# A change to a kernel

A Trainium2 kernel in raw Bass. Each change is traced through the code before it is run; then its result is given, and at the end why.

## The inputs

From the reference program:

~~~python
kernel_name = 'mk_dlrm_tower_d1_rec_r8_2b36f3'
~~~

The reference program's inputs, by name, type and shape:

~~~text
dense_ctx: float32 [2048, 16]
ids: int32 [2048, 16]
tbl_0: float32 [1250, 256]
tbl_1: float32 [12500, 256]
tbl_2: float32 [1000, 256]
tbl_3: float32 [12500, 256]
tbl_4: float32 [1250, 256]
tbl_5: float32 [1250, 256]
tbl_6: float32 [12500, 256]
tbl_7: float32 [12500, 256]
tbl_8: float32 [1000, 256]
tbl_9: float32 [12500, 256]
tbl_10: float32 [1250, 256]
tbl_11: float32 [12500, 256]
tbl_12: float32 [1250, 256]
tbl_13: float32 [12500, 256]
tbl_14: float32 [1000, 256]
tbl_15: float32 [1000, 256]
W_top1: float32 [64, 512]
b_top1: float32 [512]
W_top2: float32 [512, 256]
b_top2: float32 [256]
W_top3: float32 [256, 1]
L0_rec_Ws: float32 [3, 16, 256]
L0_rec_bs: float32 [3, 16]
~~~

## The kernel

This version passes the check below.

~~~python
from contextlib import ExitStack
import numpy as np
import concourse.bass as bass
from concourse import mybir
FP32 = mybir.dt.float32
INT32 = mybir.dt.int32
UINT32 = mybir.dt.uint32
ALU = mybir.AluOpType
ACT = mybir.ActivationFunctionType
AX = mybir.AxisListType
VOCABS = [1250, 12500, 1000, 12500, 1250, 1250, 12500, 12500, 1000, 12500, 1250, 12500, 1250, 12500, 1000, 1000]
P = 128
BATCH = 2048
F = 16
E = 256
LAYERS = 3
EC = E // P
ROWS = P // F
TILES = BATCH // ROWS
QUAD = 4
QUADS = TILES // QUAD
GROUP = 16
SLOTS = GROUP // QUAD
GROUPS = TILES // GROUP
BLOCKS = QUAD * EC * ROWS
WRAP = F + F // 2
SHIFTS = F // 2
PAIRS = SHIFTS * F + F // 2
PAIR_TILES = 2
HALVES = QUAD // PAIR_TILES
LAG1 = SLOTS + 3
LAG2 = 3 * SLOTS + 2
DENSE = 16
HID1, HID2 = 512, 256
COLS = ROWS * GROUP
H1 = HID1 // P
H2 = HID2 // P
RELUS0 = QUAD + 1
POOL_BLOCKS = {q: 8 if q < LAG1 + 1 or q > QUADS - SLOTS else 4 for q in [*range(1, LAG2 + 1), *range(QUADS - SLOTS + 1, QUADS)]}
VECTOR_QUADS = ((58, 61), (51, 53, 55, 57, 59, 62))
def others(k, q):
    return q - len([v for v in VECTOR_QUADS[k] if v < q]) if isinstance(q, int) else q
def pool_blocks(g, j):
    return POOL_BLOCKS.get(g * SLOTS + j, 0) if isinstance(g, int) else 0
def on_vector(k, q):
    return isinstance(q, int) and q in VECTOR_QUADS[k]
def at_least(eng, sem, value):
    if not isinstance(value, int) or value > 0:
        eng.wait_ge(sem, value)
def through(n):
    return min(n, GROUPS) if isinstance(n, int) else n
def exists(n, count):
    return not isinstance(n, int) or 0 <= n < count
def build(nc, tables, ids_t, id_top, id_base, w_cols, biases, ident, block_ones, own_field, ones,
          unpack_sel, dense_t, w_top1, b_top1, w_top2, b_top2, w_top3, y_out):
    ctx = ExitStack()
    with ctx:
        def sb(name, shape, dt=FP32):
            return ctx.enter_context(nc.sbuf_tensor(name, shape, dt))
        def ps(name, shape):
            return ctx.enter_context(nc.psum_tensor(name, shape, FP32))
        def sem(name):
            return ctx.enter_context(nc.semaphore(name))
        emb = sb("emb", [P, SLOTS, QUAD * E])
        emb_t = sb("emb_t", [P, SLOTS, BLOCKS * WRAP])
        prods = sb("prods", [P, 2, QUAD, EC * ROWS * PAIRS])
        relu0 = sb("relu0", [P, QUAD, PAIRS - F])
        own0 = sb("own0", [P, GROUP, F])
        own_sum0 = sb("own_sum0", [P, GROUP])
        proj = sb("proj", [P, TILES, 2, F])
        outer = sb("outer", [P, 2, 2, QUAD, F * F])
        z_all = sb("z_all", [P, LAYERS, TILES])
        z_diag = sb("z_diag", [P, 2, GROUP * F])
        z_rep = sb("z_rep", [P, 2, GROUP * F])
        ids_sb = sb("ids_sb", [P, TILES], INT32)
        rows_sb = sb("rows_sb", [P, TILES], INT32)
        rows_now = sb("rows_now", [P, GROUP], UINT32)
        id_lim = sb("id_lim", [P, 2], INT32)
        id_lim_f = sb("id_lim_f", [P, 2])
        w_sb = sb("w_sb", [P, LAYERS, EC, 2, 2 * F])
        bias_sb = sb("bias_sb", [P, LAYERS])
        ident_sb = sb("ident_sb", [P, P])
        ones_sb = sb("ones_sb", [P, P])
        own_sb = sb("own_sb", [P, F])
        unpack_sb = sb("unpack_sb", [P, LAYERS, ROWS, LAYERS * F])
        h0 = sb("h0", [LAYERS * F + DENSE, BATCH])
        w1_sb = sb("w1_sb", [LAYERS * F + DENSE, HID1])
        w2_sb = sb("w2_sb", [P, H1, HID2])
        w3_sb = sb("w3_sb", [P, H2])
        b_rows = sb("b_rows", [1, HID1 + HID2])
        one_row = sb("one_row", [1, COLS])
        h1 = sb("h1", [P, HID1 // P * COLS])
        h2 = sb("h2", [P, HID2 // P * COLS])
        y_sb = sb("y_sb", [1, BATCH])
        turn_ps = ps("turn_ps", [P, 2, QUAD * E])
        sum_ps = ps("sum_ps", [P, HALVES, 512])
        proj_ps = ps("proj_ps", [P, 512])
        rep_ps = ps("rep_ps", [P, 512])
        ids_in = sem("ids_in")
        consts_in = sem("consts_in")
        top_in = sem("top_in")
        dve_setup = sem("dve_setup")
        rows_ready = sem("rows_ready")
        rows_copied = sem("rows_copied")
        gathered = [sem(f"gathered{j}") for j in range(SLOTS)]
        turned = sem("turned")
        emb_t_ready = sem("emb_t_ready")
        prods_dve = sem("prods_dve")
        squares_ready = sem("squares_ready")
        prods_pool = sem("prods_pool")
        sums_done = sem("sums_done")
        relu0_ready = sem("relu0_ready")
        own_sum_ready = sem("own_sum_ready")
        proj_done = sem("proj_done")
        proj_ready = sem("proj_ready")
        z0_ready = sem("z0_ready")
        z_ready = [None, sem("z_ready1"), sem("z_ready2")]
        diag_ready = [sem(f"diag_ready{k}") for k in range(2)]
        rep_done = [sem(f"rep_done{k}") for k in range(2)]
        rep_ready = [sem(f"rep_ready{k}") for k in range(2)]
        outer_ready = [sem(f"outer_ready{k}") for k in range(2)]
        outer_vector = [sem(f"outer_vector{k}") for k in range(2)]
        relu_vector = [sem(f"relu_vector{k}") for k in range(2)]
        z_vector = [sem(f"z_vector{k}") for k in range(2)]
        unpacked = sem("unpacked")
        h0_ready = sem("h0_ready")
        h1_done = sem("h1_done")
        h1_ready = sem("h1_ready")
        h2_done = sem("h2_done")
        h2_ready = sem("h2_ready")
        y_done = sem("y_done")
        y_ready = sem("y_ready")
        y_stored = sem("y_stored")
        N_CONSTS = 6
        N_TOP = 7
        LAST = GROUPS + 6
        LOOP_FROM = 6
        def made(g, j):
            return 2 * (g * SLOTS + j + 1)
        def made_pool(g, j):
            return 2 * len([q for q in POOL_BLOCKS if q <= g * SLOTS + j])
        def before(g, j, by):
            return g + (j - by) // SLOTS, (j - by) % SLOTS
        def multiply(eng, j, b0, b1, own, done):
            x = emb_t[:, j, :].rearrange("p (n w) -> p n w", w=WRAP)[:, b0:b1, :]
            out = prods[:, j % 2, :, :].rearrange("p t (n k) -> p (t n) k", k=PAIRS)[:, b0:b1, :]
            step = [list(d) for d in x.ap]
            shifted = bass.AP(x.tensor, x.offset + 1, [step[0], step[1], [1, SHIFTS - 1], [1, F]])
            same = own[:, b0:b1, :]
            every = same[:, :, 0:F].rearrange("p n (u f) -> p n u f", u=1).broadcast_to([P, b1 - b0, SHIFTS - 1, F])
            eng.tensor_tensor(out[:, :, F:SHIFTS * F].rearrange("p n (s f) -> p n s f", f=F), every, shifted,
                              ALU.mult).then_inc(done, 1)
            eng.tensor_tensor(out[:, :, SHIFTS * F:], same[:, :, 0:F // 2], x[:, :, F // 2:F], ALU.mult).then_inc(done, 1)
        def quad_waits(eng, g, j):
            eng.wait_ge(emb_t_ready, 2 * (g * SLOTS + j + 1))
            at_least(eng, sums_done, HALVES * (g * SLOTS + j - 1))
        def outer_product(eng, k, g, j, out, done):
            q = g * SLOTS + j
            y = proj[:, bass.ds(q * QUAD, QUAD), k, :]
            y = y.rearrange("p t (f u) -> p t f u", u=1).broadcast_to([P, QUAD, F, F])
            z = z_rep[:, k, j * QUAD * F:(j + 1) * QUAD * F].rearrange("p (t u f) -> p t u f", u=1, f=F)
            z = z.broadcast_to([P, QUAD, F, F])
            eng.tensor_tensor(out.rearrange("p t (f g) -> p t f g", g=F), y, z, ALU.mult).then_inc(done, 1)
        def spread(eng, k, g):
            if exists(g, GROUPS):
                if k == 0:
                    eng.wait_ge(z0_ready, g + 1)
                else:
                    eng.wait_ge(z_ready[1], others(0, (g + 1) * SLOTS) * QUAD)
                    if isinstance(g, int):
                        at_least(eng, z_vector[0], (g + 1) * SLOTS - others(0, (g + 1) * SLOTS))
                at_least(eng, rep_ready[k], g)
                z = z_all[:, k, bass.ds(g * GROUP, GROUP)].rearrange("p (t u) -> p t u", u=1).broadcast_to([P, GROUP, F])
                m = own_sb[:].rearrange("p (u f) -> p u f", u=1).broadcast_to([P, GROUP, F])
                eng.tensor_tensor(z_diag[:, k, :].rearrange("p (t f) -> p t f", f=F), z, m, ALU.mult).then_inc(diag_ready[k], 1)
        def by_row(x, g):
            return x.rearrange("p (r t) -> p r t", r=ROWS)[:, :, bass.ds(g * GROUP, GROUP)]
        block = ctx.enter_context(nc.Block())
        @block.sync
        def _(sp):
            sp.dma_start(ids_sb[:], ids_t).then_inc(ids_in, 16)
            sp.dma_start(id_lim[:, 0:1], id_top).then_inc(ids_in, 16)
            sp.dma_start(id_lim[:, 1:2], id_base).then_inc(ids_in, 16)
            sp.dma_start(ident_sb[:], ident).then_inc(consts_in, 16)
            sp.dma_start(w_sb[:], w_cols).then_inc(consts_in, 16)
            sp.dma_start(bias_sb[:], biases).then_inc(consts_in, 16)
            sp.dma_start(ones_sb[:], block_ones).then_inc(consts_in, 16)
            sp.dma_start(own_sb[:], own_field).then_inc(consts_in, 16)
            sp.dma_start(unpack_sb[:], unpack_sel).then_inc(consts_in, 16)
            sp.dma_start(h0[LAYERS * F:, :], dense_t).then_inc(top_in, 16)
            sp.dma_start(w1_sb[:], w_top1).then_inc(top_in, 16)
            sp.dma_start(b_rows[:, 0:HID1], b_top1).then_inc(top_in, 16)
            sp.dma_start(w2_sb[:], w_top2).then_inc(top_in, 16)
            sp.dma_start(b_rows[:, HID1:], b_top2).then_inc(top_in, 16)
            sp.dma_start(w3_sb[:], w_top3).then_inc(top_in, 16)
            sp.dma_start(one_row[:], ones).then_inc(top_in, 16)
            sp.wait_ge(y_ready, GROUPS)
            sp.dma_start(y_out, y_sb[:]).then_inc(y_stored, 16)
            sp.wait_ge(y_stored, 16)
        @block.gpsimd
        def _(pool):
            pool.wait_ge(rows_ready, 1)
            def take_rows(g, j):
                if exists(g, GROUPS):
                    q = g * SLOTS + j
                    at_least(pool, turned, q - SLOTS + 1)
                    at_least(pool, gathered[j], g * QUAD * 16)
                    nc.gpsimd.tensor_copy(rows_now[:, j * QUAD:(j + 1) * QUAD],
                                          rows_sb[:, bass.ds(q * QUAD, QUAD)].bitcast(UINT32)).then_inc(rows_copied, 1)
            def rows_taken(g, j):
                if exists(g, GROUPS):
                    pool.wait_ge(rows_copied, g * SLOTS + j + 1)
            def gather(g, j):
                if exists(g, GROUPS):
                    for i in range(QUAD):
                        nc.gpsimd.indirect_dma_start(
                            out=emb[:, j, i * E:(i + 1) * E], out_offset=None, in_=tables,
                            in_offset=bass.IndirectOffsetOnAxis(ap=rows_now[:, j * QUAD + i:j * QUAD + i + 1], axis=0),
                        ).then_inc(gathered[j], 16)
            def products(g, j):
                if exists(g, GROUPS) and pool_blocks(g, j):
                    quad_waits(pool, g, j)
                    multiply(nc.gpsimd, j, BLOCKS - pool_blocks(g, j), BLOCKS, emb_t[:, j, :].rearrange("p (n w) -> p n w", w=WRAP), prods_pool)
            def outer_products(k, g, j):
                if exists(g, GROUPS) and not on_vector(k, g * SLOTS + j):
                    n = others(k, g * SLOTS + j)
                    pool.wait_ge(rep_ready[k], g + 1)
                    at_least(pool, z_ready[k + 1], QUAD * (n - 1))
                    outer_product(nc.gpsimd, k, g, j, outer[:, k, (n if isinstance(n, int) else j) % 2, :, :], outer_ready[k])
            def step(g):
                for j in range(SLOTS):
                    take_rows(g + 1, j)
                    rows_taken(g + 1, j)
                    g1, j1 = before(g, j, -1)
                    products(g1, j1)
                    outer_products(1, *before(g, j, LAG2))
                    gather(g + 1, j)
                    outer_products(0, *before(g, j, LAG1))
            for j in range(SLOTS):
                take_rows(0, j)
            rows_taken(0, SLOTS - 1)
            for j in range(SLOTS):
                gather(0, j)
            pool.wait_ge(consts_in, N_CONSTS * 16)
            products(0, 0)
            for g in range(LOOP_FROM):
                step(g)
            with pool.Fori(LOOP_FROM, GROUPS - 1) as g:
                step(g)
            for g in range(GROUPS - 1, LAST):
                step(g)
        @block.vector
        def _(dve):
            dve.wait_ge(ids_in, 3 * 16)
            nc.vector.tensor_copy(id_lim_f[:], id_lim[:]).then_inc(dve_setup, 1)
            dve.wait_ge(dve_setup, 1)
            nc.vector.tensor_scalar(rows_sb[:], ids_sb[:], 0.0, id_lim_f[:, 0:1], ALU.max, ALU.min).then_inc(dve_setup, 1)
            dve.wait_ge(dve_setup, 2)
            nc.vector.tensor_scalar(rows_sb[:], rows_sb[:], id_lim_f[:, 1:2], None, ALU.add).then_inc(rows_ready, 1)
            dve.wait_ge(consts_in, N_CONSTS * 16)
            def finish0(g):
                if exists(g, GROUPS):
                    dve.wait_ge(relu0_ready, RELUS0 * SLOTS * (g + 1))
                    nc.vector.tensor_reduce(own_sum0[:], own0[:], AX.X, ALU.add).then_inc(own_sum_ready, 1)
                    dve.wait_ge(own_sum_ready, g + 1)
                    z = z_all[:, 0, bass.ds(g * GROUP, GROUP)]
                    nc.vector.scalar_tensor_tensor(out=z, in0=z, scalar=2.0, in1=own_sum0[:],
                                                   op0=ALU.mult, op1=ALU.add).then_inc(z0_ready, 1)
            def products(g, j):
                if exists(g, GROUPS):
                    quad_waits(dve, g, j)
                    multiply(nc.vector, j, 0, BLOCKS - pool_blocks(g, j), turn_ps[:, j % 2, :].rearrange("p (n f) -> p n f", f=F), prods_dve)
            def whole_quad(k, g, j):
                if on_vector(k, g * SLOTS + j):
                    q = g * SLOTS + j
                    n = VECTOR_QUADS[k].index(q) + 1
                    x = prods[:, 0, 2 * k + n % 2, 0:QUAD * F * F].rearrange("p (t n) -> p t n", t=QUAD)
                    dve.wait_ge(sums_done, HALVES * SLOTS * GROUPS)
                    dve.wait_ge(rep_ready[k], g + 1)
                    outer_product(nc.vector, k, g, j, x, outer_vector[k])
                    dve.wait_ge(outer_vector[k], n)
                    nc.vector.tensor_scalar(x, x, bias_sb[:, k + 1:k + 2], 0.0, ALU.add, ALU.max).then_inc(relu_vector[k], 1)
                    dve.wait_ge(relu_vector[k], n)
                    nc.vector.tensor_reduce(z_all[:, k + 1, q * QUAD:(q + 1) * QUAD], x, AX.X, ALU.add).then_inc(z_vector[k], 1)
            def step(g):
                for j in range(SLOTS):
                    products(*before(g, j, -1))
                    if j == 0:
                        spread(nc.vector, 1, g - 3)
                        finish0(g - 1)
                    if j == 1:
                        spread(nc.vector, 0, g - 1)
                    if isinstance(g, int):
                        whole_quad(0, *before(g, j, LAG1))
                        whole_quad(1, *before(g, j, LAG2))
            products(0, 0)
            for g in range(LOOP_FROM):
                step(g)
            with dve.Fori(LOOP_FROM, GROUPS - 1) as g:
                step(g)
            for g in range(GROUPS - 1, LAST):
                step(g)
        @block.scalar
        def _(act):
            act.wait_ge(consts_in, N_CONSTS * 16)
            def take_turned(g, j):
                if exists(g, GROUPS):
                    q = g * SLOTS + j
                    act.wait_ge(turned, q + 1)
                    at_least(act, prods_dve, made(g - 1, j))
                    if pool_blocks(g - 1, j):
                        at_least(act, prods_pool, made_pool(g - 1, j))
                    at_least(act, proj_done, 2 * g - 1 + j // 2)
                    src = turn_ps[:, j % 2, :].rearrange("p (n f) -> p n f", f=F)
                    out = emb_t[:, j, :].rearrange("p (n w) -> p n w", w=WRAP)
                    nc.scalar.copy(out[:, :, 0:F], src).then_inc(emb_t_ready, 1)
                    nc.scalar.copy(out[:, :, F:WRAP], src[:, :, 0:F // 2]).then_inc(emb_t_ready, 1)
            def squares(g, j):
                if exists(g, GROUPS):
                    q = g * SLOTS + j
                    act.wait_ge(emb_t_ready, 2 * (q + 1))
                    at_least(act, sums_done, HALVES * (q - 1))
                    out = prods[:, j % 2, :, :].rearrange("p t (n k) -> p (t n) k", k=PAIRS)[:, :, 0:F]
                    nc.scalar.square(out, emb_t[:, j, :].rearrange("p (n w) -> p n w", w=WRAP)[:, :, 0:F]).then_inc(squares_ready, 1)
            def take_proj(g):
                if exists(g, GROUPS):
                    act.wait_ge(proj_done, 2 * g + 2)
                    nc.scalar.copy(proj[:, bass.ds(g * GROUP, GROUP), :, :],
                                   proj_ps[:].rearrange("p (k t f) -> p t k f", k=2, f=F)).then_inc(proj_ready, 1)
            def relu_pairs(g, j):
                if exists(g, GROUPS):
                    q = g * SLOTS + j
                    for i in range(QUAD):
                        h, t = i // PAIR_TILES, i % PAIR_TILES
                        act.wait_ge(sums_done, HALVES * q + h + 1)
                        nc.scalar.activation(relu0[:, i, :], sum_ps[:, h, t * PAIRS + F:(t + 1) * PAIRS], ACT.Relu,
                                             bias=bias_sb[:, 0:1], accum_out=z_all[:, 0, bass.ds(q * QUAD + i, 1)]).then_inc(relu0_ready, 1)
                    at_least(act, own_sum_ready, g)
                    own = sum_ps[:, :, 0:PAIR_TILES * PAIRS].rearrange("p h (t k) -> p h t k", k=PAIRS)[:, :, :, 0:F]
                    nc.scalar.activation(own0[:, j * QUAD:(j + 1) * QUAD, :].rearrange("p (h t) f -> p h t f", h=HALVES), own,
                                         ACT.Relu, bias=bias_sb[:, 0:1]).then_inc(relu0_ready, 1)
            def relu_outer(k, g, j):
                if exists(g, GROUPS) and not on_vector(k, g * SLOTS + j):
                    q = g * SLOTS + j
                    n = others(k, q)
                    act.wait_ge(outer_ready[k], n + 1)
                    for i in range(QUAD):
                        x = outer[:, k, (n if isinstance(n, int) else j) % 2, i, :]
                        nc.scalar.activation(x, x, ACT.Relu, bias=bias_sb[:, k + 1:k + 2],
                                             accum_out=z_all[:, k + 1, bass.ds(q * QUAD + i, 1)]).then_inc(z_ready[k + 1], 1)
            def take_rep(k, g):
                if exists(g, GROUPS):
                    act.wait_ge(rep_done[k], g + 1)
                    at_least(act, outer_ready[k], others(k, g * SLOTS))
                    if isinstance(g, int):
                        at_least(act, outer_vector[k], g * SLOTS - others(k, g * SLOTS))
                    nc.scalar.copy(z_rep[:, k, :], rep_ps[:, 0:GROUP * F]).then_inc(rep_ready[k], 1)
            def step(g):
                for j in range(SLOTS):
                    relu_pairs(*before(g, j, 1))
                    if j == 2:
                        take_rep(1, g - 3)
                    relu_outer(0, *before(g, j, LAG1 + 1))
                    if j == 0:
                        take_unpacked(g - 5)
                        relu_hidden2(g - 6)
                    if j == 1:
                        take_output(g - 6)
                        relu_hidden1(g - 5)
                    if j == 3:
                        take_proj(g)
                        take_rep(0, g - 1)
                    take_turned(*before(g, j, -2))
                    squares(*before(g, j, -1))
                    relu_outer(1, *before(g, j, LAG2 + 1))
            def take_unpacked(g):
                if exists(g, GROUPS):
                    act.wait_ge(unpacked, g + 1)
                    nc.scalar.copy(by_row(h0[0:LAYERS * F, :], g),
                                   rep_ps[0:LAYERS * F, 0:COLS].rearrange("p (r t) -> p r t", r=ROWS)).then_inc(h0_ready, 1)
            def relu_hidden1(g):
                if exists(g, GROUPS):
                    act.wait_ge(h1_done, g + 1)
                    nc.scalar.activation(h1[:], proj_ps[:, 0:H1 * COLS], ACT.Relu).then_inc(h1_ready, 1)
            def relu_hidden2(g):
                if exists(g, GROUPS):
                    act.wait_ge(h2_done, g + 1)
                    nc.scalar.activation(h2[:], proj_ps[:, 0:H2 * COLS], ACT.Relu).then_inc(h2_ready, 1)
            def take_output(g):
                if exists(g, GROUPS):
                    act.wait_ge(y_done, g + 1)
                    nc.scalar.copy(by_row(y_sb[:], g), rep_ps[0:1, 0:COLS].rearrange("p (r t) -> p r t", r=ROWS)).then_inc(y_ready, 1)
            take_turned(0, 0)
            take_turned(0, 1)
            squares(0, 0)
            step(0)
            act.wait_ge(top_in, N_TOP * 16)
            for g in range(1, LOOP_FROM):
                step(g)
            with act.Fori(LOOP_FROM, GROUPS - 1) as g:
                step(g)
            for g in range(GROUPS - 1, LAST):
                step(g)
        @block.tensor
        def _(pe):
            pe.wait_ge(consts_in, N_CONSTS * 16)
            def turn(g, j):
                if exists(g, GROUPS):
                    q = g * SLOTS + j
                    pe.wait_ge(gathered[j], (g + 1) * QUAD * 16)
                    at_least(pe, emb_t_ready, 2 * (q - 1))
                    at_least(pe, prods_dve, made(*before(g, j, 2)))
                    for i in range(QUAD * EC):
                        last = nc.tensor.transpose(turn_ps[:, j % 2, i * P:(i + 1) * P], emb[:, j, i * P:(i + 1) * P], ident_sb[:])
                    last.then_inc(turned, 1)
            def sum_pairs(g, j):
                if exists(g, GROUPS):
                    q = g * SLOTS + j
                    pe.wait_ge(squares_ready, q + 1)
                    pe.wait_ge(prods_dve, made(g, j))
                    if pool_blocks(g, j):
                        pe.wait_ge(prods_pool, made_pool(g, j))
                    for h in range(HALVES):
                        at_least(pe, relu0_ready, RELUS0 * q)
                        x = prods[:, j % 2, h * PAIR_TILES:(h + 1) * PAIR_TILES, :]
                        x = x.rearrange("p t (c r k) -> p c r t k", c=EC, r=ROWS)
                        for c in range(EC):
                            for odd in range(2):
                                for s in range(ROWS // 2):
                                    last = nc.tensor.matmul(
                                        sum_ps[s * 2 * F:(s + 1) * 2 * F, h, 0:PAIR_TILES * PAIRS], w_sb[:, 0, c, odd, :],
                                        x[:, c, 2 * s + odd, :, :], start=c == 0 and odd == 0, stop=c == EC - 1 and odd == 1)
                        last.then_inc(sums_done, 1)
            def project(g, half):
                if exists(g, GROUPS):
                    quads = SLOTS // 2
                    cols = quads * QUAD * F
                    pe.wait_ge(emb_t_ready, 2 * (g * SLOTS + (half + 1) * quads))
                    at_least(pe, proj_ready, g)
                    at_least(pe, h1_ready, g - 4)
                    x = emb_t[:, half * quads:(half + 1) * quads, :].rearrange("p q (t c r w) -> p c r (q t) w", t=QUAD, c=EC, r=ROWS)
                    for k in range(2):
                        out = proj_ps[:, (2 * k + half) * cols:(2 * k + half + 1) * cols]
                        for c in range(EC):
                            for odd in range(2):
                                for s in range(ROWS // 2):
                                    last = nc.tensor.matmul(out[s * 2 * F:(s + 1) * 2 * F, :], w_sb[:, k + 1, c, odd, :],
                                                            x[:, c, 2 * s + odd, :, 0:F],
                                                            start=c == 0 and odd == 0, stop=c == EC - 1 and odd == 1)
                    last.then_inc(proj_done, 1)
            def repeat_z(k, g):
                if exists(g, GROUPS):
                    pe.wait_ge(diag_ready[k], g + 1)
                    if k == 0:
                        at_least(pe, rep_ready[1], g - 1)
                    else:
                        pe.wait_ge(rep_ready[0], through(g + 2))
                        at_least(pe, y_ready, g - 2)
                    nc.tensor.matmul(rep_ps[:, 0:GROUP * F], ones_sb[:], z_diag[:, k, :], start=True, stop=True).then_inc(rep_done[k], 1)
            def step(g):
                for j in range(SLOTS):
                    turn(*before(g, j, -2))
                    sum_pairs(g, j)
                    if j == 1:
                        repeat_z(1, g - 3)
                        project(g, 0)
                    if j == 2:
                        repeat_z(0, g - 1)
                        project(g, 1)
                    if j == 3:
                        unpack(g - 4)
                        hidden2(g - 5)
                    if j == 0:
                        output(g - 6)
                        hidden1(g - 5)
            def unpack(g):
                if exists(g, GROUPS):
                    for k in range(1, LAYERS):
                        quads = others(k - 1, (g + 1) * SLOTS)
                        pe.wait_ge(z_ready[k], quads * QUAD)
                        if isinstance(g, int):
                            at_least(pe, z_vector[k - 1], (g + 1) * SLOTS - quads)
                    pe.wait_ge(rep_ready[0], through(g + 4))
                    pe.wait_ge(rep_ready[1], through(g + 2))
                    for r in range(ROWS):
                        for k in range(LAYERS):
                            last = nc.tensor.matmul(rep_ps[0:LAYERS * F, r * GROUP:(r + 1) * GROUP], unpack_sb[:, k, r, :],
                                                    z_all[:, k, bass.ds(g * GROUP, GROUP)], start=k == 0, stop=k == LAYERS - 1)
                    last.then_inc(unpacked, 1)
            def hidden1(g):
                if exists(g, GROUPS):
                    pe.wait_ge(h0_ready, g + 1)
                    at_least(pe, h2_ready, g)
                    for i in range(H1):
                        out = proj_ps[:, i * COLS:(i + 1) * COLS]
                        nc.tensor.matmul(out, w1_sb[:, i * P:(i + 1) * P], by_row(h0[:], g), start=True, stop=False)
                        last = nc.tensor.matmul(out, b_rows[:, i * P:(i + 1) * P], one_row[:], start=False, stop=True)
                    last.then_inc(h1_done, 1)
            def hidden2(g):
                if exists(g, GROUPS):
                    pe.wait_ge(h1_ready, g + 1)
                    pe.wait_ge(proj_ready, through(g + 6))
                    for i in range(H2):
                        out = proj_ps[:, i * COLS:(i + 1) * COLS]
                        for a in range(H1):
                            nc.tensor.matmul(out, w2_sb[:, a, i * P:(i + 1) * P], h1[:, a * COLS:(a + 1) * COLS],
                                             start=a == 0, stop=False)
                        last = nc.tensor.matmul(out, b_rows[:, HID1 + i * P:HID1 + (i + 1) * P], one_row[:], start=False, stop=True)
                    last.then_inc(h2_done, 1)
            def output(g):
                if exists(g, GROUPS):
                    pe.wait_ge(h2_ready, g + 1)
                    pe.wait_ge(h0_ready, through(g + 2))
                    for i in range(H2):
                        last = nc.tensor.matmul(rep_ps[0:1, 0:COLS], w3_sb[:, i:i + 1], h2[:, i * COLS:(i + 1) * COLS],
                                                start=i == 0, stop=i == H2 - 1)
                    last.then_inc(y_done, 1)
            turn(0, 0)
            turn(0, 1)
            step(0)
            pe.wait_ge(top_in, N_TOP * 16)
            for g in range(1, LOOP_FROM):
                step(g)
            with pe.Fori(LOOP_FROM, GROUPS - 1) as g:
                step(g)
            for g in range(GROUPS - 1, LAST):
                step(g)
def shape_constants():
    row_of = np.arange(P) // F
    unpack = np.zeros((ROWS, F, LAYERS, ROWS, LAYERS, F), np.float32)
    for r in range(ROWS):
        for k in range(LAYERS):
            unpack[r, range(F), k, r, k, range(F)] = 1.0
    return dict(
        id_top=np.tile(np.array(VOCABS, np.int32) - 1, ROWS).reshape(P, 1),
        id_base=np.tile(np.cumsum([0] + VOCABS[:-1]).astype(np.int32), ROWS).reshape(P, 1),
        ident=np.eye(P, dtype=np.float32), block_ones=(row_of[:, None] == row_of[None, :]).astype(np.float32),
        ones=np.ones((1, COLS), np.float32), own_field=np.tile(np.eye(F, dtype=np.float32), (ROWS, 1)),
        unpack_sel=unpack.reshape(P, LAYERS, ROWS, LAYERS * F))
def kernel(**inputs):
    import concourse.bacc as bacc
    from concourse.bass_utils import run_bass_kernel_spmd
    x = {name: np.asarray(a) for name, a in inputs.items()}
    ids = x["ids"].reshape(ROWS, TILES, F).transpose(0, 2, 1).reshape(P, TILES)
    w = x["L0_rec_Ws"].reshape(LAYERS, F, EC, P).transpose(3, 0, 2, 1)
    w_cols = np.zeros((P, LAYERS, EC, 2, 2 * F), w.dtype)
    w_cols[:, :, :, 0, :F] = w
    w_cols[:, :, :, 1, F:] = w
    const = shape_constants()
    arrays = {
        "tables": np.concatenate([x[f"tbl_{i}"] for i in range(F)], axis=0),
        "ids_t": ids, "id_top": const["id_top"], "id_base": const["id_base"],
        "w_cols": w_cols, "biases": np.tile(x["L0_rec_bs"].T, (ROWS, 1)),
        "ident": const["ident"], "block_ones": const["block_ones"], "own_field": const["own_field"],
        "ones": const["ones"], "unpack_sel": const["unpack_sel"], "dense_t": x["dense_ctx"].T,
        "w_top1": x["W_top1"], "b_top1": x["b_top1"].reshape(1, HID1),
        "w_top2": x["W_top2"].reshape(H1, P, HID2).transpose(1, 0, 2), "b_top2": x["b_top2"].reshape(1, HID2),
        "w_top3": x["W_top3"].reshape(H2, P).T,
    }
    arrays = {name: np.ascontiguousarray(a) for name, a in arrays.items()}
    nc = bacc.Bacc("TRN2", target_bir_lowering=False, num_devices=1)
    args = [nc.dram_tensor(name, a.shape, mybir.dt.from_np(a.dtype), kind="ExternalInput").ap() for name, a in arrays.items()]
    y = nc.dram_tensor("y", (1, BATCH), FP32, kind="ExternalOutput").ap()
    build(nc, *args, y)
    r = run_bass_kernel_spmd(nc, [arrays], core_ids=[0])
    return r.results[0]["y"].reshape(BATCH, 1)
~~~

## The check

Each version is built for the chip and then run in the instruction-level simulator with its race detector on. The run must end, and the outputs must be finite and agree with the reference within bounds. A version can fail by a data race, a semaphore race, a deadlock, NaN or inf, wrong values, a read of memory that it has not written, or a refusal by the build. The simulator fills memory that was never written with NaN and refuses most reads of bytes that still belong to an earlier tile.

## Change 1, to the kernel above

~~~diff
--- before.py
+++ after.py
@@ -399,8 +399,52 @@
                 step(g)
             with act.Fori(LOOP_FROM, GROUPS - 1) as g:
                 step(g)
-            for g in range(GROUPS - 1, LAST):
-                step(g)
+            step(GROUPS - 1)
+            def layer(k, *quads):
+                for q in quads:
+                    relu_outer(k, *divmod(q, SLOTS))
+            last = GROUPS - 1
+            relu_pairs(last, SLOTS - 1)
+            layer(0, 56)
+            layer(1, 49)
+            take_unpacked(last - 4)
+            relu_hidden2(last - 5)
+            layer(0, 57)
+            layer(1, 50)
+            take_output(last - 5)
+            relu_hidden1(last - 4)
+            take_rep(1, last - 2)
+            layer(0, 59)
+            take_rep(0, last)
+            layer(1, 52)
+            take_unpacked(last - 3)
+            relu_hidden2(last - 4)
+            layer(0, 60)
+            take_output(last - 4)
+            relu_hidden1(last - 3)
+            take_rep(1, last - 1)
+            layer(0, 62, 63)
+            layer(1, 54)
+            take_unpacked(last - 2)
+            relu_hidden2(last - 3)
+            layer(1, 56)
+            take_output(last - 3)
+            relu_hidden1(last - 2)
+            layer(1, 58)
+            take_rep(1, last)
+            layer(1, 60)
+            take_unpacked(last - 1)
+            relu_hidden2(last - 2)
+            layer(1, 61)
+            take_output(last - 2)
+            relu_hidden1(last - 1)
+            layer(1, 63)
+            relu_hidden2(last - 1)
+            take_output(last - 1)
+            take_unpacked(last)
+            relu_hidden1(last)
+            relu_hidden2(last)
+            take_output(last)
         @block.tensor
         def _(pe):
             pe.wait_ge(consts_in, N_CONSTS * 16)
@@ -507,10 +551,10 @@
                                              start=a == 0, stop=False)
                         last = nc.tensor.matmul(out, b_rows[:, HID1 + i * P:HID1 + (i + 1) * P], one_row[:], start=False, stop=True)
                     last.then_inc(h2_done, 1)
-            def output(g):
+            def output(g, ahead=2):
                 if exists(g, GROUPS):
                     pe.wait_ge(h2_ready, g + 1)
-                    pe.wait_ge(h0_ready, through(g + 2))
+                    pe.wait_ge(h0_ready, through(g + ahead))
                     for i in range(H2):
                         last = nc.tensor.matmul(rep_ps[0:1, 0:COLS], w3_sb[:, i:i + 1], h2[:, i * COLS:(i + 1) * COLS],
                                                 start=i == 0, stop=i == H2 - 1)
@@ -523,8 +567,18 @@
                 step(g)
             with pe.Fori(LOOP_FROM, GROUPS - 1) as g:
                 step(g)
-            for g in range(GROUPS - 1, LAST):
-                step(g)
+            for g in range(GROUPS - 1, GROUPS + 3):
+                step(g)
+            last = GROUPS - 1
+            output(last - 2)
+            hidden1(last - 1)
+            hidden2(last - 1)
+            output(last - 1, 1)
+            pe.wait_ge(y_ready, last)
+            unpack(last)
+            hidden1(last)
+            hidden2(last)
+            output(last, 1)
 def shape_constants():
     row_of = np.arange(P) // F
     unpack = np.zeros((ROWS, F, LAYERS, ROWS, LAYERS, F), np.float32)
~~~

### Trace

1. The diff, hunk by hunk.
 - Scalar tail: the steps g=15..21 become `step(GROUPS - 1)` plus a hand-written list. It touches, among others, z_all, z_rep, h0, h1, h2, y_sb, outer, reads of rep_ps and proj_ps, and the semaphores z_ready, rep_ready, h0_ready, h1_ready, h2_ready and y_ready.
 - `output(g, ahead=2)`: the h0_ready bound becomes a parameter.
 - Tensor tail: steps 15..18 stay. Steps 19..21 become output(13), hidden1(14), hidden2(14), output(14,1), a wait y_ready>=15, unpack(15), hidden1(15), hidden2(15), output(15,1).
 - No shape, buffer or semaphore is new.

2. Is any scalar call lost or doubled? After step(15), the work done covers pairs to q=62, outer0 to 55 (60+3-8), outer1 to 48 (60+3-15), unpacked 10, hidden2 9, output 9, hidden1 10, rep1 12 and rep0 14.
 - Remaining outer0 is 56..63 without vector quads 58 and 61. The list has 56,57,59,60,62,63.
 - Remaining outer1 is 49..63 without 51,53,55,57,59,62. The list has 49,50,52,54,56,58,60,61,63.
 - Unpacked 11..15, hidden2 10..15, output 10..15, hidden1 11..15, rep1 13..15, rep0 15 and pairs 63 each appear once and ascending. Counting waits keep their meaning.

3. Tensor calls. Step 18 ends with output(12), hidden1(13), repeat_z(1,15), unpack(14), hidden2(13). The tail supplies output 13..15, hidden1 14..15, hidden2 14..15 and unpack 15. Nothing is missing.

4. Can the new scalar order block? First stretch, after step(15).
 - relu_pairs(63) needs sums_done 127 then 128; sum_pairs(63) needs relu0_ready 315, given by pairs 62.
 - outer0 56 and outer1 49 come from Pool step 15 j3, needing rep_ready[0]>=15 and rep_ready[1]>=13, both met.
 - take_unpacked(11): unpack(11) needs rep_ready[0]>=15, rep_ready[1]>=13 and z_ready[2]>=192 (quad 47), all set in step 15.
 - relu_hidden2(10) needs hidden2(10): h1_ready 11, proj_ready 16. Met.

5. Second stretch.
 - Tensor step 16: output(10) needs h2_ready 11 and h0_ready 12, now given. take_output(10) and relu_hidden1(11) follow.
 - repeat_z(1,13) needs y_ready 11 and diag_ready[1] 14; spread(1,13) needs z_ready[1]>=224 (quad 55). Met.
 - take_rep(1,13) needs outer_ready[1]>=others(1,52)=51 (Pool quad 50) and outer_vector[1]>=1. Vector reaches quad 51 at step 16 j1, after spread(0,15) and whole_quad(0,58), which need only rep_ready[0]>=15 and pairs 63.
 - layer(0,59): Pool first does outer1 52 (rep_ready[1]>=14, given; z_ready[2]>=200), then outer0 59 with z_ready[1]>=228, quads to 56.
 - take_rep(0,15): repeat_z(0,15) needs rep_ready[1]>=14; outer_ready[0]>=59 is reached with quad 59; outer_vector[0]>=1. No cycle.

6. Middle stretch.
 - unpack(12) needs z_ready[2]>=204 (quad 50), z_vector[1]>=1, rep_ready[0]>=16, all earlier in the list.
 - layer(0,60) needs rep_ready[0]>=16. Met.
 - take_output(11) needs h0_ready 13 and h2_ready 12. Met.
 - take_rep(1,14): spread(1,14) needs z_ready[1]>=236, which quad 59 supplies; y_ready 12; outer_ready[1]>=53 (Pool quad 54, needing z_ready[2]>=204); outer_vector[1]>=3 (vector quad 55, after vector quad 0/61 with rep_ready[0]>=16).
 - layer(0,62,63): Pool does outer1 56 between them, needing rep_ready[1]>=15 and z_ready[2]>=208, i.e. quad 52. Both precede. Quad 63 needs z_ready[1]>=240, quad 60.
 - take_unpacked(13): z_ready[2]>=212 needs quad 54, placed just before it, and z_vector[1]>=3.

7. Late stretch.
 - take_output(12) needs h2_ready 13 and h0_ready 14. Met.
 - layer(1,58) needs z_ready[2]>=212. Met.
 - take_rep(1,15): y_ready 13; spread(1,15) needs z_ready[1]>=248 (62 quads) and z_vector[0]>=2; outer_ready[1]>=55; outer_vector[1]>=5 (vector quad 59, rep_ready[1]>=15). Met.
 - layer(1,60) needs rep_ready[1]>=16. unpack(14) needs z_ready[2]>=220, quad 58.
 - layer(1,61) needs z_ready[2]>=220; layer(1,63) needs >=224, quad 60.

8. End.
 - output(13) needs h2_ready 14 and h0_ready 15; take_output(13) follows. hidden1(14) feeds relu_hidden1(14), hidden2(14) feeds relu_hidden2(14).
 - output(14,1) asks h0_ready 15, not 16, so it does not wait for unpack(15), which comes later on the tensor queue. With the default `ahead=2` that order would have blocked.
 - take_output(14) raises y_ready to 15, freeing unpack(15): z_ready[2]>=232 (58 quads), z_vector[1]>=6 (quad 62, rep_ready[1]>=16). Then h0_ready 16, hidden1(15), hidden2(15), output(15,1), and y_ready 16 releases the store.

9. Is rep_ps ever overwritten before its read? unpack→output pairs wait on h0_ready, output→repeat_z(1) on y_ready, repeat_z→repeat_z/unpack on rep_ready.
 - New pair: output(14) directly after output(13), with no y_ready wait between. It waits h2_ready>=15. On the scalar queue `take_output(last - 2)` stands before `relu_hidden2(last - 1)`. The Trainium skill (TensorE: Matmul & The Clock Gate) states ScalarE is strict FIFO, and the passing unpack also leaned on z_ready implying an earlier take_output. The read is ordered.
 - output(14)→unpack(15): `pe.wait_ge(y_ready, last)` closes it.
 - unpack(15)→output(15): h0_ready 16.

10. Is proj_ps, h1 or h2 overwritten early?
 - hidden2(g) waits h1_ready g+1, so the bank has been read; hidden1(15) waits h2_ready>=15.
 - relu_hidden2(14) writes h2 after h2_done 15, and output(13) precedes hidden2(14) in the tensor order. The Trainium skill (the same page) says matmuls start and complete in program order.
 - relu_hidden1(15) waits h1_done 16, behind hidden2(14). Safe.

11. z_rep: each take_rep keeps its outer_ready and outer_vector waits. outer buffers: Pool's z_ready waits are unchanged and scalar quad order is ascending. The names `last` and `layer` are local integers and a helper; nested functions assign their own `last`. Operands are those of existing calls.

12. The forecast is a pass. The riskiest access is output(14) writing rep_ps after take_output(13), closed by h2_ready>=15 through scalar order. The remaining risk is a miscounted wait in the long tail, but none was found.

Verdict before the run: it passes the check (chance of passing: 91 in 100).

### Result

The version passed the check.

## Why change 1 passed

A near version deadlocked:

~~~text
DeadlockException: Deadlock detected!
simulate(): machine quiescent with 12 timeline(s) still parked — deadlock:
  Core 0: ACT waits for PE, PE waits for ACT.
  The program has branches, so an instruction said to be still to come may never run.
  Core 0: ACT is stuck at I-2624 (EventSemaphore, just before kernel.py:357): rep_done1 (Sem126) is 13 and must be >= 14. PE I-5127 (Matmult, kernel.py:503) would add 1, but PE is stuck at it; 2 more instructions would add to it.
[cut]
~~~

From that version to this one:

~~~diff
--- before.py
+++ after.py
@@ -412,7 +412,7 @@
             layer(0, 57)
             layer(1, 50)
-            take_rep(1, last - 2)
             take_output(last - 5)
             relu_hidden1(last - 4)
+            take_rep(1, last - 2)
             layer(0, 59)
             take_rep(0, last)
~~~

The tightest place is the cycle between `take_rep(1, last - 2)` on the Scalar engine and group 13's `repeat_z` on the Tensor engine. That matmul has `at_least(pe, y_ready, g - 2)`, which is 11 for g=13. The eleventh `y_ready` increment comes from `take_output(10)`, which is `take_output(last - 5)`. This version lists `take_output(last - 5)` first, so `y_ready` reaches 11, the matmul adds the fourteenth `rep_done1`, and `act.wait_ge(rep_done[k], g + 1)` passes.

The near version puts `take_rep(1, last - 2)` before it. The message fits: the Scalar engine holds at `rep_done1` 13, needing 14, and the Tensor engine is stuck at the Matmult that would add 1. The message does not print the semaphore on that side; by the code it is likely `y_ready` at 10, needing 11.

The rule comes from the code: a hand-ordered Scalar list must give the `y_ready` increment for group g-3 before it waits for `rep_done[1]` of group g. The later pairs keep it: `take_output(11)` stands before `take_rep(1, last - 1)`, and `take_output(12)` before `take_rep(1, last)`. The removed loop kept it too, with `take_output(g - 6)` at j=1 and `take_rep(1, g - 3)` at j=2. No chip run is shown.

The trace in hindsight. The forecast was right. Step 5 decided it: "repeat_z(1,13) needs y_ready 11", given by `take_output(10)`, which the near version's run confirms. Steps 6 and 7 carry the same check to `y_ready` 12 and 13.

Step 6 is false in a detail: "all earlier in the list" includes `z_vector[1]>=1`, but that increment comes from the Vector engine's `whole_quad` for quad 51, not from the Scalar list. Step 5 had already shown that this quad can run, so the wait is met.

Step 9 rests completion on a page saying ScalarE queues are strict FIFO. The pass shows that the race detector accepted `output(14)` after `take_output(13)`; for the chip this stays not run.

To carry over. When an engine's loop tail is unrolled into a hand-ordered list, check for each wait that the other engine's matching instruction does not itself need an increment placed later in the same list.
